# A change to a kernel

A Trainium2 kernel in raw Bass. Each change is traced through the code before it is run; then its result is given, and at the end why.

## The inputs

From the reference program:

~~~python
kernel_name = 'mk_hybrid_d2_jaxref_r8_2f08df'
~~~

The reference program's inputs, by name, type and shape:

~~~text
L0_attn_a_hidden_states: float32 [1, 1024, 256]
L0_attn_a_Wq: float32 [256, 256]
L0_attn_a_bq: float32 [256]
L0_attn_a_Wk: float32 [256, 256]
L0_attn_a_bk: float32 [256]
L0_attn_a_Wv: float32 [256, 256]
L0_attn_a_bv: float32 [256]
L0_attn_a_Wo: float32 [256, 256]
L0_attn_a_bo: float32 [256]
L0_attn_a_truth_gate: float32 [1]
L0_attn_a_balance_gate: float32 [1]
L0_attn_a_order_gate: float32 [1]
L0_attn_a_justice_gate: float32 [1]
L0_attn_a_harmony_gate: float32 [1]
L0_attn_b_Wq: float32 [256, 192]
L0_attn_b_Wk: float32 [256, 192]
L0_attn_b_Wv: float32 [256, 384]
L0_attn_b_Wa: float32 [256, 6]
L0_attn_b_Wb: float32 [256, 6]
L0_attn_b_Wg: float32 [256, 384]
L0_attn_b_Wo: float32 [384, 256]
L0_attn_b_conv_wq: float32 [192, 4]
L0_attn_b_conv_wk: float32 [192, 4]
L0_attn_b_conv_wv: float32 [384, 4]
L0_attn_b_A_log: float32 [6]
L0_attn_b_dt_bias: float32 [6]
L0_attn_b_norm_weight: float32 [64]
L0_ffn_W_up: float32 [1024, 256]
L0_ffn_W_gate: float32 [1024, 256]
L0_ffn_W_down: float32 [256, 1024]
L1_attn_a_key: float32 [2, 256, 256]
L1_attn_a_value: float32 [2, 256, 256]
L1_attn_a_Wqkv: float32 [768, 256]
L1_attn_a_Wproj: float32 [256, 256]
L1_attn_a_bproj: float32 [256]
L1_attn_b_Wqd: float32 [256, 64]
L1_attn_b_Wqu: float32 [64, 256]
L1_attn_b_Wqr: float32 [64, 1024]
L1_attn_b_Wkvd: float32 [256, 64]
L1_attn_b_Wku: float32 [64, 256]
L1_attn_b_Wvu: float32 [64, 256]
L1_attn_b_Wkr: float32 [256, 64]
L1_attn_b_Wo: float32 [256, 256]
L1_ffn_gate_w: float32 [8, 256]
L1_ffn_w_up: float32 [704, 256]
L1_ffn_w_gate: float32 [704, 256]
L1_ffn_w_down: float32 [256, 704]
L1_ffn_up_A: float32 [8, 16, 256]
L1_ffn_up_B: float32 [8, 704, 16]
L1_ffn_gate_A: float32 [8, 16, 256]
L1_ffn_gate_B: float32 [8, 704, 16]
L1_ffn_down_A: float32 [8, 16, 704]
L1_ffn_down_B: float32 [8, 256, 16]
~~~

## The kernel

This version passes the check below. Parts that the changes do not touch are left out, as marked.

~~~python
from contextlib import ExitStack
import numpy as np
import concourse.bass as bass
from concourse import mybir
F32 = mybir.dt.float32
BF16 = mybir.dt.bfloat16
U32 = mybir.dt.uint32
ALU = mybir.AluOpType
ACT = mybir.ActivationFunctionType
AX = mybir.AxisListType
P = 128
S = 1024
D = 256
NT = S // P
KT = D // P
HALF = 512
NH2 = S // HALF
# ... lines 18 to 21 left out
class Core:
    def __init__(self, nc, ctx):
        self.nc, self.ctx, self.n, self.sems = nc, ctx, 0, []
        self.X = self.sb("x_tokens", [P, NT, D], F32)
        self.XNT = self.sb("xn_features", [P, KT, S], F32)
# ... lines 27 to 37 left out
        self.psum = self.ps("psum", [P, 8, HALF], F32)
# ... lines 39 to 52 left out
        self.retired += self.sems
        self.sems, self.next_sems = self.next_sems, []
    def clear_retired(self):
        self.nc.clear_and_free_semaphores(self.retired)
        self.retired = []
# ... lines 58 to 68 stand in the diff
        self.xn_act, self.xn_dve, self.turned, self.taken = (
            sem(n) for n in ("xn_by_act", "xn_by_dve", "transposed", "taken"))
        self.taken_last = sem("second_features_of_last_taken") if split else None
    def stats(self, dve, t):
        dve.bn_stats(self.core.stats[:, t, :], self.core.X[:, t, :]).then_inc(self.summed, 1)
# ... lines 74 to 77 left out
    def inverse(self, dve, p):
        core, two, t = self.core, slice(2 * p, 2 * p + 2), 2 * p + 1
        dve.wait_ge(self.std_done, p + 1)
        dve.reciprocal(core.rstd[:, two], core.std[:, two]).then_inc(self.rstd_done, 1)
# ... lines 82 to 84 left out
        if p not in self.odd_by_act:
            dve.tensor_scalar(self.xn[:, t, :], core.X[:, t, :], core.mv[:, t, 0:1], core.rstd[:, t:t + 1],
                              ALU.subtract, ALU.mult).then_inc(self.xn_dve, 1)
# ... lines 88 to 112 left out
        core = self.core
# ... lines 114 to 120 left out
    def act(self, act):
        core = self.core
        def take(p):
# ... lines 124 to 128 left out
            act.activation(core.XNT[:, :, 2 * p * P:(2 * p + 2) * P],
                           core.psum[:, self.bank + p, :].rearrange("p (f n) -> p f n", f=KT), ACT.Copy).then_inc(self.taken, 1)
# ... lines 131 to 151 left out
    def pe(self, pe, p):
# ... lines 153 to 156 left out
        split = self.split and p == self.PAIRS - 1
# ... lines 158 to 167 left out
    def keep_busy(self, pe, bank, n, tiles=2):
# ... lines 169 to 171 left out
    def pe_behind(self, pe, t):
        behind = t - self.behind - 1
        if behind >= 0 and behind % 2 == 0:
            self.pe(pe, behind // 2)
        if t == NT - 1:
            for p in range(behind // 2 + 1, self.PAIRS):
# ... lines 178 to 183 left out
                elif p == self.PAIRS - 1:
                    self.keep_busy(pe, self.bank + p, self.awaited)
# ... lines 186 to 189 left out
def load_inputs(nc, core, x_dram, loads, gates, first):
    X, ident = core.X, core.ident
    zeroed, made = core.sem("ident_zeroed"), core.sem("consts_made")
    x_loaded = [core.sem(f"x_loaded_{p}") for p in range(Norm.PAIRS)]
    with ExitStack() as tmp:
        norm = Norm(core, "in", tmp, split=False)
        spare = core.sb("spare_root", [P, 1], F32, tmp)
        with nc.Block() as block:
# ... lines 198 to 220 left out
            def _(pe):
# ... lines 222 to 224 left out
                for p in range(Norm.PAIRS):
                    norm.pe(pe, p)
                    if p == 2:
                        pe.wait_ge(norm.taken, 2)
# ... lines 229 to 244 left out
class Ternary:
    HEADS_EACH, FROM = HEADS // 3, 1
    def __init__(self, core, sources, scope):
        self.core, self.sources = core, sources
# ... lines 249 to 253 left out
        core, n = self.core, KT * DE // SLICES
# ... lines 255 to 259 left out
        self.half = core.sb("half_scales", [P, 2], F32, scope)
        self.loaded = [core.sem(f"ternary_w{i}_loaded") for i in range(3)]
# ... lines 262 to 281 left out
    def pool(self, pool):
        steps = [0]
        def link(instruction):
            steps[0] += 1
            instruction.then_inc(self.total, 1)
            pool.wait_ge(self.total, steps[0])
        for i, signs in enumerate((self.ups, self.gates, self.downs)):
# ... lines 289 to 297 left out
            for j in range(SLICES):
# ... lines 299 to 306 left out
                pool.tensor_tensor(flat[:, j, :], self.high[:, j % 2, :], self.side[:, j % 2, :],
                                   ALU.subtract).then_inc(self.signed, 1)
def ternary_ffn(nc, core, tag, weights, loads, early=None):
    scale, ups, gates, downs = weights.scale, weights.ups, weights.gates, weights.downs
    X, XNT, psum = core.X, core.XNT, core.psum
# ... lines 312 to 316 left out
    with ExitStack() as tmp:
# ... lines 318 to 323 left out
        norm = Norm(core, tag, tmp, early=early)
        cols = lambda half: slice(half * HALF, (half + 1) * HALF)
        units = [(e, half) for half in range(NH2) for e in range(NE)]
        with nc.Block() as block:
# ... lines 328 to 375 left out
            def _(act):
                for half in range(NH2):
                    act.activation(XP[:, 0, 0, cols(half)], XNT[:, 0, cols(half)], ACT.Copy).then_inc(x_high, 1)
# ... lines 379 to 398 left out
            def _(dve):
                for half in range(NH2):
                    dve.tensor_copy(XP[:, 0, 1, cols(half)], XNT[:, 1, cols(half)]).then_inc(x_high_last, 1)
                    for k in range(KT):
                        dve.wait_ge((x_high, x_high_last)[k], half + 1)
                        dve.tensor_tensor(xr[:, k, cols(half)], XNT[:, k, cols(half)], XP[:, 0, k, cols(half)],
                                          ALU.subtract).then_inc(x_rest, 1)
                    for k in range(KT):
                        dve.wait_ge(x_mid, half * KT + k + 1)
                        dve.tensor_tensor(XP[:, 2, k, cols(half)], xr[:, k, cols(half)], XP[:, 1, k, cols(half)],
                                          ALU.subtract).then_inc(x_low, 1)
                for u in range(len(units) + 2):
# ... lines 411 to 418 left out
                    if 1 <= u <= len(units):
# ... lines 420 to 423 left out
                        dve.tensor_tensor(hr[:, (u - 1) % 2, :], h32[:, (u - 1) % 2, :], HP[:, 0, e, cols(half)],
                                          ALU.subtract).then_inc(h_rest, 1)
                    if u >= 2:
                        e, half = units[u - 2]
                        dve.wait_ge(h_mid, u - 1)
                        dve.tensor_tensor(HP[:, 2, e, cols(half)], hr[:, u % 2, :], HP[:, 1, e, cols(half)],
                                          ALU.subtract).then_inc(h_low, 1)
# ... lines 431 to 440 left out
def attention_heads(nc, core, tag, causal, V, O, q_max, k_max, keys, queries, shift_row, exp_kw,
                    shift_dt, out, mask=None, head_loads=None, prep=None, rope=None, aside=None):
    psum, ident = core.psum, core.ident
# ... lines 444 to 477 left out
    with ExitStack() as tmp:
# ... lines 479 to 494 left out
        with nc.Block() as block:
# ... lines 496 to 616 left out
            def _(dve):
# ... lines 618 to 637 left out
                def turned(h):
# ... lines 639 to 641 left out
                    if h >= 2:
                        t4 = o[:, 0:D].rearrange("p (b g d) -> p b g d", b=2, g=4)
                        dve.reciprocal(rc[:, h % 2, :, :], t4[:, :, :, HD]).then_inc(r_done, 1)
# ... lines 645 to 719 left out
                out.act(act, out_bank)
class HeadsOut:
    def __init__(self, core, tag, O, wo, OT, xn, bias=None, x_ready=None, wo_ready=None, next_loads=None, early=None):
        self.core, self.O, self.wo, self.OT, self.bias = core, O, wo, OT, bias
        self.x_ready, self.wo_ready, self.next_loads = x_ready, wo_ready, next_loads
# ... lines 725 to 731 stand in the diff
                                self.O[:, 4 * half + i, f * P:(f + 1) * P], self.core.ident[:])
        last.then_inc(self.turned, 1)
    def product(self, pe, t, k):
        last = pe.matmul(self.core.psum[:, t % 4, 0:D], self.OT[:, k, t * P:(t + 1) * P], self.wo[:, k, :],
                         start=(k == 0), stop=(k == KT - 1))
        if k == KT - 1:
            last.then_inc(self.ready, 1)
    def pe(self, pe, bank):
# ... lines 740 to 742 left out
        self.turn(pe, bank(0), 1, 0)
        self.product(pe, 0, 0)
        pe.wait_ge(self.first_kept_late, 1)
        self.turn(pe, bank(1), 1, 1)
# ... lines 747 to 754 left out
        self.norm.pe_behind(pe, NT - 1)
    def features(self, f, half):
        return self.OT[:, f, half * HALF:(half + 1) * HALF]
    def act(self, act, bank):
        bias = lambda f: 0.0 if self.bias is None else self.bias[:, f:f + 1]
        act.wait_ge(self.turned, 1)
        act.activation(self.features(0, 0), self.core.psum[:, bank(0), :], ACT.Identity, bias=bias(0)).then_inc(self.first_kept, 1)
        for half in range(NH2):
            act.wait_ge(self.turned, NH2 + half + 1)
            act.activation(self.features(1, half), self.core.psum[:, bank(half), :], ACT.Identity,
                           bias=bias(1)).then_inc(self.second_kept, 1)
        self.norm.act(act)
    def dve(self, dve, bank):
        X = self.core.X
        dve.wait_ge(self.turned, 2)
        if self.bias is None:
            dve.tensor_copy(self.features(0, 1), self.core.psum[:, bank(1), :]).then_inc(self.first_kept_late, 1)
# ... lines 772 to 776 left out
        for t in range(NT):
            dve.wait_ge(self.ready, t + 1)
            dve.tensor_tensor(X[:, t, :], self.core.psum[:, t % 4, 0:D], X[:, t, :], ALU.add).then_inc(self.added, 1)
# ... lines 780 to 792 left out
class Gates:
    def __init__(self, core, d):
        self.core, self.d = core, d
# ... lines 796 to 801 left out
        self.loaded, self.rows_in, self.squashed, self.steps, self.all_rows, self.scaled, self.exp_done = (
            core.sem("gates_" + n) for n in ("loaded", "rows_loaded", "exp", "sigmoid", "on_all_rows", "scales", "factor"))
# ... lines 804 to 810 left out
    def sigmoid(self, dve):
# ... lines 812 to 814 left out
        dve.reciprocal(self.two[:], self.two[:]).then_inc(self.steps, 1)
    def spread(self, pe):
        pe.wait_ge(self.steps, 2)
        pe.matmul(self.core.psum[:, 6, 0:2], self.core.ones[:], self.two[:], start=True, stop=True).then_inc(self.all_rows, 1)
# ... lines 819 to 833 left out
def attention16_early(sem, core, tag, wq_d, wk_d):
    wq, wk = (core.arena[:, a:a + KT * D].rearrange("p (k n) -> p k n", k=KT)
              for a in (PARTS_ARENA, PARTS_ARENA + KT * D))
    loaded, ready = sem(f"{tag}_wq_wk_loaded"), sem(f"{tag}_qk_projected")
# ... lines 838 to 846 left out
    def early(pe, half):
# ... lines 848 to 850 left out
def attention16(nc, core, tag, early, wv_d, wo_d, bo_d, gates, next_loads, aside=None, next_early=None):
    X, XNT, psum, ident = core.X, core.XNT, core.psum, core.ident
    sem = lambda n: core.sem(f"{tag}_{n}")
    wq, wk, first_loaded, _, _, project, qk_ready = early
    with ExitStack() as tmp:
# ... lines 856 to 858 left out
        with ExitStack() as tmp2:
# ... lines 860 to 868 left out
            loaded, pads = sem("loaded"), sem("pads_made")
# ... lines 870 to 881 left out
            def loads(sp):
                for w, w_d in ((wv, wv_d), (wo, wo_d)):
                    sp.dma_start(w[:], w_d.rearrange("(k p) n -> p k n", p=P)).then_inc(loaded, 16)
                sp.dma_start(bo[:], bo_d.rearrange("(a n) -> a n", a=1).broadcast_to([P, D])).then_inc(loaded, 16)
            class Prep:
                @staticmethod
                def bank(n, half):
# ... lines 889 to 926 left out
                def act(act, _):
                    copied = lambda n: dict(func=ACT.Copy, scale=scale_of(n)) if gates is None else dict(
                        func=ACT.Identity, bias=bias_of(n))
                    def high_of(n, half):
                        act.wait_ge(qk_ready, NH2 * half + n + 1)
                        act.activation(parts[:, ORDER[n], 0, cols(half)], Prep.bank(n, half), **copied(n)).then_inc(hi, 1)
# ... lines 933 to 935 left out
                    def keep_full(n, half):
                        act.wait_ge(qk_ready, NH2 * n + half + 1)
                        act.activation(full[:, n % 2, cols(half)], Prep.bank(n, half), **copied(n)).then_inc(full_done, 1)
# ... lines 939 to 970 left out
                def dve(dve, _):
                    for half in range(NH2):
                        for n in range(2):
# ... lines 974 to 979 left out
                            dve.scalar_tensor_tensor(rest[:, n, cols(half)], Prep.bank(n, half), by,
                                                     parts[:, ORDER[n], 0, cols(half)], op, ALU.subtract).then_inc(r1, 1)
                            dve.wait_ge(mid, j + 1)
                            dve.tensor_tensor(parts[:, ORDER[n], 2, cols(half)], rest[:, n, cols(half)],
                                              parts[:, ORDER[n], 1, cols(half)], ALU.subtract).then_inc(lo, 1)
                @staticmethod
                def pool(pool):
# ... lines 987 to 992 left out
                    else:
                        pool.wait_ge(gates.exp_done, 1)
                        pool.tensor_copy(V[:, :, :, HD], gates.factor[:].unsqueeze(2).broadcast_to([P, NT, HEADS])).then_inc(pads, 1)
                    pool.wait_ge(pads, 3)
                    pool.wait_ge(lo, FIRST)
                    for n in range(2, 4):
                        pool.wait_ge(hi, FIRST + n - 1)
                        pool.tensor_tensor(rest[:, n % 2, :], full[:, n % 2, :], parts[:, ORDER[n], 0, :],
                                           ALU.subtract).then_inc(r1, 1)
                        pool.wait_ge(mid, FIRST + n - 1)
                        pool.tensor_tensor(parts[:, ORDER[n], 2, :], rest[:, n % 2, :], parts[:, ORDER[n], 1, :],
                                           ALU.subtract).then_inc(lo, 1)
                    pool.wait_ge(loaded, 48)
                    for t in range(NT):
                        pool.tensor_tensor(X[:, t, :], X[:, t, :], bo[:], ALU.add).then_inc(bias_in, 1)
# ... lines 1008 to 1051 left out
            out = HeadsOut(core, tag, O, wo, full, rest[:].rearrange("p u n -> p (u n)").rearrange("p (t d) -> p t d", d=D),
                           bias=gates.bv if gates else None, x_ready=bias_in, next_loads=loads_after if next_loads else None,
                           early=next_early)
# ... lines 1055 to 1059 left out
def project_out(nc, core, tag, O, wo, next_loads, tiles=KT, OT=None, xn=None, bias=None):
    X, psum, ident = core.X, core.psum, core.ident
    turned, kept, ready, added = (core.sem(f"{tag}_{n}") for n in ("o_turned", "o_features", "proj", "added"))
    with ExitStack() as tmp:
        OT = core.sb("attended_features", [P, tiles, S], F32, tmp) if OT is None else OT
        norm = Norm(core, tag, tmp, xn, 1, behind=4, lagging=True)
        with nc.Block() as block:
# ... lines 1067 to 1074 left out
            def _(pe):
                for n in range(NH2 * tiles):
                    half, f = n // tiles, n % tiles
                    if n >= 4:
                        pe.wait_ge(kept, n - 3)
# ... lines 1080 to 1083 left out
                for t in range(NT):
                    pe.wait_ge(kept, tiles * (t // 4 + 1))
# ... lines 1086 to 1093 left out
            def _(act):
                for n in range(NH2 * tiles):
                    half, f = n // tiles, n % tiles
                    act.wait_ge(turned, n + 1)
                    act.activation(OT[:, f, half * HALF:(half + 1) * HALF], psum[:, n % 4, :], ACT.Identity,
                                   bias=0.0 if bias is None else bias[:, f:f + 1]).then_inc(kept, 1)
                norm.act(act)
            @block.vector
            def _(dve):
                for t in range(NT):
                    dve.wait_ge(ready, t + 1)
                    dve.tensor_tensor(X[:, t, :], psum[:, 4 + t % 4, 0:D], X[:, t, :], ALU.add).then_inc(added, 1)
# ... lines 1106 to 1109 left out
NF = FW // P
TAPS = 4
# ... lines 1112 to 1118 left out
CB = GH * (S // P) // NBT
# ... lines 1120 to 1122 left out
EA_ARENA = GH * NT * P
def gated_delta_early(core, tag, d):
# ... lines 1125 to 1127 left out
    cw = core.arena[:, EA_ARENA:EA_ARENA + NF * TAPS].rearrange("p (f t) -> p f t", t=TAPS)
    loaded = core.next_sem(tag + "_w_loaded")
    def loads(sp):
# ... lines 1131 to 1133 left out
        sp.dma_start(cw.rearrange("p f t -> p (f t)"), d["conv"]).then_inc(loaded, 16)
    return wqkv, wgab, cw, loaded, loads
def gated_delta(nc, core, tag, d, early):
# ... lines 1137 to 1139 left out
    X, XNT, psum, ident = core.X, core.XNT, core.psum, core.ident
    sem = lambda n: core.sem(f"{tag}_{n}")
    with ExitStack() as tmp:
# ... lines 1143 to 1155 left out
        with ExitStack() as mid_scope:
# ... lines 1157 to 1182 left out
            def turn_rows(dve, n):
                dve.transpose(MA[n].rearrange("p c t -> p (c t)"), AD[n][:].rearrange("p c j -> p (c j)")
                              ).then_inc(t_turned[n], 1)
# ... lines 1186 to 1219 left out
            with ExitStack() as tmp2:
# ... lines 1221 to 1224 left out
                with ExitStack() as tmp3:
                    sb3 = lambda n, shape, dt=F32: core.sb(n, shape, dt, tmp3)
                    wqkv, wgab, cw, loaded, _ = early
                    Y = PT[:].rearrange("p (f a) n -> p f (a n)", f=NF)
                    proj, tapped, conv = sem("proj"), sem("tap"), sem("conv")
                    silu, turned, kept = sem("silu"), sem("turned"), sem("kept")
# ... lines 1231 to 1241 left out
                    with nc.Block() as block:
# ... lines 1243 to 1248 left out
                        def _(pool):
                            pool.affine_select(out=tri[:], in_=core.ones_sq[:], compare_op=ALU.is_ge, fill=0.0,
                                               base=0, pattern=[[1, P]], channel_multiplier=-1).then_inc(tri_made, 1)
# ... lines 1252 to 1352 left out
                with ExitStack() as tmp3:
# ... lines 1354 to 1362 left out
                    with nc.Block() as block:
# ... lines 1364 to 1405 left out
                        def _(dve):
                            n = [0]
                            def link(i):
                                n[0] += 1
                                i.then_inc(ch, 1)
                                dve.wait_ge(ch, n[0])
# ... lines 1412 to 1448 left out
            with ExitStack() as tmp2:
# ... lines 1450 to 1452 left out
                turned, kept = sem("qk_turned"), [sem("qk_kept_even"), sem("qk_kept_odd")]
# ... lines 1454 to 1461 left out
                def of(a, b):
                    h, t = b
                    return a[:, NT * h:NT * (h + 2)].rearrange("p (a t) n -> p a t n", a=2)[:, :, t:t + 2]
# ... lines 1465 to 1565 left out
            TT = core.sb("t_inverse_transposed", [P, GH * NT, P], F32, mid_scope)
            nWT = core.sb("minus_w_features", [P, 2, S], F32, mid_scope)
            with ExitStack() as tmp2:
# ... lines 1569 to 1583 left out
                bank = lambda b, i: psum[:, 2 * (b % BANKS) + i, 0:CB * T32].rearrange("p (c n) -> p c n", n=T32)
# ... lines 1585 to 1588 left out
                BANKS = 3
# ... lines 1590 to 1617 left out
                def join(copy, b, **kw):
                    for q in (0, 2):
                        copy(TT[group(q), blk(b), group(q + 1)], bank(b, 1)[group(q)], **kw).then_inc(joined[b], 1)
                with nc.Block() as block:
# ... lines 1622 to 1755 left out
                    def _(act):
# ... lines 1757 to 1761 left out
                        def keep_x32(b):
                            act.wait_ge(x_in, b + 1)
                            for q in (1, 3):
                                act.activation(X32[group(q), b], bank(b, 0)[group(q)], ACT.Copy).then_inc(x_kept, 1)
# ... lines 1766 to 1769 left out
                        for n in range(2 * NH2):
# ... lines 1771 to 1773 left out
                            act.activation(QET[0:w, f, half * HALF:(half + 1) * HALF], psum[0:w, n, :], ACT.Copy).then_inc(qe_kept, 1)
# ... lines 1775 to 1838 left out
            with ExitStack() as tmp2:
# ... lines 1840 to 1854 left out
                with nc.Block() as block:
# ... lines 1856 to 1895 left out
                    def _(dve):
                        def mean_squares(t):
                            dve.wait_ge(squared, t + 1)
                            dve.reduce_sum(ms[:, t], sq[:, t % 2].rearrange("p (h c) -> p h c", c=GV), AX.X).then_inc(summed, 1)
                            dve.wait_ge(summed, t + 1)
                            dve.tensor_scalar(ms[:, t], ms[:, t], 1.0 / GV, RMS_EPS, ALU.mult, ALU.add).then_inc(ms_done, 1)
                        def norm_and_gate(t):
                            by_head = O[:, t].rearrange("p (h c) -> p h c", c=GV)
                            dve.wait_ge(rooted, t + 1)
                            dve.reciprocal(rr[:, t], ms[:, t]).then_inc(rr_done, 1)
# ... lines 1906 to 1952 left out
            project_out(nc, core, tag, O, wo, None, tiles=3,
                        OT=PT[:].rearrange("p c n -> p (c n)")[:, 0:3 * S].rearrange("p (f n) -> p f n", f=3),
                        xn=TT[:].rearrange("p c n -> p (c n)")[:, 0:NT * D].rearrange("p (t n) -> p t n", t=NT))
NX = 8
RANK = 16
TOPK = 2
# ... lines 1959 to 1962 left out
LAST = [slice(half * (DH % P), (half + 1) * (DH % P)) for half in range(NH2)]
assert 2 * (DH % P) == P
def routed_weights(core, d):
# ... lines 1966 to 1971 left out
    w = {"gate": take(KT, NX), "up": take(KT, DH), "gt": take(KT, DH), "upA": take(KT, P), "gtA": take(KT, P),
         "upB": take(DH), "gtB": take(DH), "down": take(NFT, D), "dnA": take(NFT, P), "dnB": take(D), "expert": take(P)}
    router_loaded, loaded = core.next_sem("router_loaded"), core.next_sem("routed_w_loaded")
    full = (NFT - 1) * P
    def loads(sp):
        sp.dma_start(w["gate"], d["gate"].rearrange("(k p) n -> p k n", p=P)).then_inc(router_loaded, 16)
        sp.dma_start(w["expert"], d["expert"]).then_inc(router_loaded, 16)
        for name in ("upA", "gtA", "up", "gt"):
            sp.dma_start(w[name], d[name].rearrange("(k p) n -> p k n", p=P)).then_inc(loaded, 16)
        for name in ("upB", "gtB", "dnB"):
            sp.dma_start(w[name], d[name]).then_inc(loaded, 16)
        for name in ("down", "dnA"):
            sp.dma_start(w[name][:, 0:NFT - 1, :], d[name][0:full, :].rearrange("(k p) n -> p k n", p=P)
                         ).then_inc(loaded, 16)
            for half in range(NH2):
                sp.dma_start(w[name][LAST[half], NFT - 1, :], d[name][full:DH, :]).then_inc(loaded, 16)
    return w, loads, router_loaded, loaded, 16 * (4 + 3 + 2 * 3)
LOGITS_BANK = 1
def logits_of(pe, core, w, t):
    for k in range(KT):
# ... lines 1992 to 2003 stand in the diff
    sem = lambda n: core.sem(f"{tag}_{n}")
    with ExitStack() as tmp:
        sb = lambda n, shape, dt=F32: core.sb(n, shape, dt, tmp)
        MASK = sb("expert_mask", [P, TOPK, S])
        CB = sb("weight_rows", [P, TOPK, S])
        H = sb("slot_hidden", [P, TOPK, NFT, S])
        MX = sb("mixed_hidden", [P, NFT, S])
        DL = sb("lora_down", [P, S])
        with ExitStack() as tmp2:
            sb2 = lambda n, shape, dt=F32: core.sb(n, shape, dt, tmp2)
            LG, m8 = sb2("logits", [P, NT, NX]), sb2("sorted", [P, NT, 8])
            ix, ixf = sb2("indices", [P, NT, 8], U32), sb2("indices_f", [P, NT, TOPK])
            pm, gm, ps_, rs = (sb2(n, [P, TOPK]) for n in ("part_max", "all_max", "part_sum", "inv_sum"))
            ev, cw = sb2("exp_top", [P, NT, TOPK]), sb2("weights", [P, NT, TOPK])
            mk = sb2("wide_rows", [P, 2, TOPK, NT, P])
            lg_in, lg_out, top, idx, ch = sem("logits"), sem("logits_kept"), sem("top"), sem("index"), sem("chain")
            pmax, gmax, dif, ex, tot, tot_in = sem("part_max"), sem("all_max"), sem("dif"), sem("exp"), sem("part_sum"), sem("total")
            wide, turned, kept = sem("wide"), sem("turned"), sem("kept")
            tot_read = sem("total_read")
            Z = sb2("lora_in", [P, 2, TOPK, S])
            sil, gc = sb2("silu", [P, 2, HALF]), sb2("gate_weighted", [P, 2, HALF])
            MD = sb2("mask_differences", [P, S])
            d1 = MD
            d_in, d_part, d_done, out_in, added = sem("d_in"), sem("d_part"), sem("d_done"), sem("out_in"), sem("added")
            norm = Norm(core, tag, tmp2, early=next_layer.early) if out_dram is None else None
            D_BANK, OUT_BANK = ((6, 7), (4, 5)), (6, 7, 4, 5)
            z_in, z_done, up_in, silu, gated, hid, mixed = (sem(n) for n in
                ("z_in", "z_done", "up_in", "silu", "gated", "hidden", "mixed"))
# ... lines 2032 to 2037 stand in the diff
                if half is None:
                    return [(LAST[h], slice(FT[f][0], DH), kept_in(h)) for h in range(NH2)]
                return [(slice(0, P), slice(FT[f][0], FT[f][0] + P), kept_in(half))]
            steps = [(0, 0)] + [s for p in range(1, NP) for s in ((p, 0), (p - 1, 1))] + [(NP - 1, 1)]
            at = {s: i for i, s in enumerate(steps)}
            with nc.Block() as block:
                @block.sync
                def _(sp):
                    if next_layer:
                        next_layer.loads(sp)
                    if out_dram is not None:
                        for p in range(NT // 2):
                            sp.wait_ge(added, 2 * p + 2)
                            sp.dma_start(out_dram[2 * p * P:(2 * p + 2) * P, :].rearrange("(t p) d -> p t d", p=P),
                                         X[:, 2 * p:2 * p + 2, :]).then_inc(core.stored, 16)
                        sp.wait_ge(core.stored, 16 * (NT // 2))
# ... lines 2054 to 2060 stand in the diff
                    def lora_in(half):
                        for j in range(2):
                            pe.wait_ge(z_done, TOPK + 1 + j)
                            for k in range(KT):
                                lora_part(half, j, k)
                    def base_part(p, j):
                        for kk in range(KT):
                            for rows, features, cols in tiles(p):
                                pe.matmul(psum[rows, 2 * (p % BUF) + j, :], w[("up", "gt")[j]][:, kk, features],
                                          XNT[:, kk, cols], start=(kk == 0), stop=False, skip_group_check=True)
                    def base(p):
                        for j in range(2):
                            base_part(p, j)
                    def turn_rows(kind, half):
                        pe.wait_ge(wide, 2 * half + kind + 1)
                        for k in range(TOPK):
                            n = TOPK * (2 * half + kind) + k
                            if n >= 2:
                                pe.wait_ge(kept, n - 1)
                            for j in range(4):
                                last = pe.transpose(psum[:, 4 + n % 2, j * P:(j + 1) * P],
                                                    mk[:, kind, k, 4 * half + j, :], ident[:])
                            last.then_inc(turned, 1)
                    if router_loaded:
# ... lines 2085 to 2108 stand in the diff
                        if (p, k) == (2, 0):
                            pe.wait_ge(kept, 2 * TOPK * NH2)
                        if k == 0 and p >= BUF:
                            pe.wait_ge(silu, at[p - BUF, 1] + 1)
                            pe.wait_ge(gated, at[p - BUF, 1] + 1)
                        if k == 0 and p >= 2:
                            base(p)
                        if f == 0:
                            pe.wait_ge(z_done, 2 * TOPK * half + 2 * (k + 1))
# ... lines 2118 to 2120 left out
                        for j, wl in enumerate(("upB", "gtB")):
                            for rows, features, cols in tiles(p):
                                last = pe.matmul(psum[rows, 2 * (p % BUF) + j, :], w[wl][:, features], Z[:, j, k, cols],
                                                 start=False, stop=True, skip_group_check=True)
                            last.then_inc(up_in, 1)
                    def lora_down(half):
                        for k in range(TOPK):
                            for f in range(NFT - 1):
                                last = pe.matmul(psum[:, D_BANK[half][k], :], w["dnA"][:, f, :],
                                                 H[:, k, f, half * HALF:(half + 1) * HALF],
# ... lines 2131 to 2137 left out
                    for k in range(TOPK):
                        for half in range(NH2):
                            last = pe.matmul(psum[:, D_BANK[half][k], :], w["dnA"][LAST[half], NFT - 1, :],
                                             H[LAST[half], k, NFT - 1, 0:HALF], start=(half == 1), stop=(half == 0),
# ... lines 2142 to 2146 left out
                    for t in range(NT):
                        bank = OUT_BANK[t % 4]
# ... lines 2149 to 2164 left out
                def _(pool):
                    pool.wait_ge(pmax, 1)
                    pool.partition_all_reduce(gm[:], pm[:], P, bass.bass_isa.ReduceOp.max).then_inc(gmax, 1)
# ... lines 2168 to 2174 left out
                def _(act):
                    act.wait_ge(dif, 1)
                    act.activation(ev[:], ev[:], ACT.Exp).then_inc(ex, 1)
                    def keep_rows(half):
                        for kind, o in enumerate((MASK, CB)):
                            for k in range(TOPK):
                                n = TOPK * (2 * half + kind) + k
                                act.wait_ge(turned, n + 1)
                                act.activation(o[:, k, half * HALF:(half + 1) * HALF], psum[:, 4 + n % 2, :],
                                               ACT.Copy).then_inc(kept, 1)
                    keep_rows(0)
                    for i, (p, k) in enumerate(steps):
# ... lines 2187 to 2191 left out
                        act.activation(sil[:, i % 2, :], psum[:, 2 * (p % BUF), :], ACT.Silu).then_inc(silu, 1)
                    if norm:
                        norm.act(act)
                @block.vector
                def _(dve):
                    c = [0]
                    def link(i):
# ... lines 2199 to 2220 stand in the diff
                                if kind:
                                    last = dve.tensor_scalar(mk[:, 1, k, t, :], core.ones_sq[:], cw[:, t, k:k + 1], None, ALU.mult)
                                else:
# ... lines 2224 to 2246 stand in the diff
                    for i, (p, k) in enumerate(steps):
                        half, f = pairs[p]
                        dve.wait_ge(up_in, 2 * i + 2)
                        for rows, _, cols in tiles(p):
                            last = dve.tensor_tensor(gc[rows, i % 2, :], psum[rows, 2 * (p % BUF) + 1, :], CB[rows, k, cols],
# ... lines 2252 to 2257 left out
                        if i == 1:
                            lora_masked(1)
                            dve.wait_ge(kept, 2 * TOPK * NH2)
                    if next_layer:
                        next_layer.rotate_weights(dve)
                    for half in range(NH2):
                        cols = slice(half * HALF, (half + 1) * HALF)
                        for k, o in enumerate((DL, d1)):
                            dve.wait_ge(d_in, 2 * half + k + 1)
                            dve.tensor_tensor(o[:, cols], psum[:, D_BANK[half][k], :], MASK[:, k, cols],
# ... lines 2268 to 2270 left out
                    for t in range(NT):
                        dve.wait_ge(out_in, t + 1)
                        dve.tensor_tensor(X[:, t, :], psum[:, OUT_BANK[t % 4], 0:D], X[:, t, :], ALU.add).then_inc(added, 1)
                        if norm:
                            dve.wait_ge(added, t + 1)
                            norm.dve(dve, t)
# ... lines 2277 to 2282 left out
class LatentEarly:
    def __init__(self, core, tag, d, scope):
        self.core, self.d = core, d
# ... lines 2286 to 2289 left out
        self.loaded, self.l_in = core.next_sem(tag + "_first_loaded"), core.next_sem(tag + "_l_in")
# ... lines 2291 to 2311 left out
    def early(self, pe, half):
        pe.wait_ge(self.loaded, 96)
        self.latents(pe, half)
def latent_attention(nc, core, tag, d, early, next_loads, next_early):
    X, XNT, psum, ident = core.X, core.XNT, core.psum, core.ident
# ... lines 2317 to 2319 left out
    with ExitStack() as tmp:
# ... lines 2321 to 2323 left out
        with ExitStack() as tmpA:
# ... lines 2325 to 2336 left out
            loaded, masks_made, pads = sem("loaded"), sem("masks_made"), sem("pads_made")
# ... lines 2338 to 2619 left out
            out = HeadsOut(core, tag, O, wo, qT, kT[:].rearrange("p f n -> p (f n)").rearrange("p (t d) -> p t d", d=D),
                           wo_ready=wo_loaded, early=next_early)
# ... lines 2622 to 2627 left out
def build(nc, a, out):
    with ExitStack() as ctx:
        core = Core(nc, ctx)
        of = lambda prefix: {k[2:]: a[k] for k in a if k.startswith(prefix)}
# ... lines 2632 to 2638 left out
        delta = gated_delta_early(core, "gd", of("g_"))
        ternary_ffn(nc, core, "f0", ternary, delta[-1])
        core.layer_done()
        gated_delta(nc, core, "gd", of("g_"), delta)
        core.layer_done()
        early = attention16_early(core.next_sem, core, "ac", a["c_wq"], a["c_wk"])
        ternary_ffn(nc, core, "f1", ternary, early[3], early[4])
        ternary_scope.close()
# ... lines 2647 to 2659 stand in the diff
    c = np.ascontiguousarray
    i = {k: np.asarray(v) for k, v in inputs.items()}
    a = {
        "x": c(i["L0_attn_a_hidden_states"][0]),
        "a_wq": c(i["L0_attn_a_Wq"].T), "a_wk": c(i["L0_attn_a_Wk"].T), "a_wv": c(i["L0_attn_a_Wv"].T),
# ... lines 2665 to 2716 left out
~~~

## The check

Each version is built for the chip and then run in the instruction-level simulator with its race detector on. The run must end, and the outputs must be finite and agree with the reference within bounds. A version can fail by a data race, a semaphore race, a deadlock, NaN or inf, wrong values, a read of memory that it has not written, or a refusal by the build. The simulator fills memory that was never written with NaN and refuses most reads of bytes that still belong to an earlier tile.

## Change 1, to the kernel above

~~~diff
--- before.py
+++ after.py
@@ -58,11 +58,11 @@
 class Norm:
     PAIRS = NT // 2
     def __init__(self, core, tag, scope, room=None, awaited=2, early=None, behind=3, bank=0,
-                 lagging=False, fill=(0, 0), afterwards=None, split=True):
+                 lagging=False, fill=(0, 0), afterwards=None, split=True, odd_by_act=0):
         self.core, sem, self.awaited, self.early, self.behind = core, lambda n: core.sem(f"{tag}_next_{n}"), awaited, early, behind
         self.bank, self.lagging, self.fill, self.afterwards, self.split = bank, lagging, fill, afterwards, split
         self.other = 0 if lagging else 1
-        self.odd_by_act = range(2 if lagging else 0)
+        self.odd_by_act = range(odd_by_act)
         self.xn = core.sb("xn", [P, NT, D], F32, scope) if room is None else room
         self.summed, self.mv_done, self.std_done, self.rstd_done, self.shift_done = (
             sem(n) for n in ("summed", "mean_var", "std", "rstd", "shift"))
@@ -725,7 +725,8 @@
         self.turned, self.first_kept, self.first_kept_late, self.second_kept, self.ready, self.added = (
             core.sem(f"{tag}_{n}") for n in ("o_turned", "first_features_kept", "first_features_kept_late",
                                              "second_features_kept", "proj", "added"))
-        self.norm = Norm(core, tag, None, xn, 1, behind=NT - 1, bank=4, lagging=True, fill=(2, 3), afterwards=early)
+        self.norm = Norm(core, tag, None, xn, 1, behind=NT - 1, bank=4, lagging=True, fill=(2, 3), afterwards=early,
+                         odd_by_act=2)
     def turn(self, pe, bank, f, half):
         for i in range(4):
             last = pe.transpose(self.core.psum[:, bank, i * P:(i + 1) * P],
@@ -1992,12 +1993,14 @@
         last = pe.matmul(core.psum[:, LOGITS_BANK, t * NX:(t + 1) * NX], core.XNT[:, k, t * P:(t + 1) * P],
                          w["gate"][:, k, :], start=(k == 0), stop=(k == KT - 1))
     return last
-def routed_early(core, w, router_loaded):
+EARLY_LORA_BANK = 2
+def lora_early(core, w, loaded=None, all_loaded=None):
     def early(pe, half):
-        if router_loaded:
-            pe.wait_ge(router_loaded, 32)
-        for t in range(4 * half, 4 * half + 4):
-            logits_of(pe, core, w, t)
+        if loaded:
+            pe.wait_ge(loaded, all_loaded)
+        for k in range(KT):
+            pe.matmul(core.psum[:, EARLY_LORA_BANK, :], w["upA"][:, k, :], core.XNT[:, k, half * HALF:(half + 1) * HALF],
+                      start=(k == 0), stop=(k == KT - 1))
     return early
 def routed_ffn(nc, core, tag, w, router_loaded, loaded, all_loaded, next_layer, out_dram=None):
     X, XNT, psum, ident = core.X, core.XNT, core.psum, core.ident
@@ -2032,6 +2035,7 @@
             mask_diff = sem("mask_difference")
             pairs = [(half, f) for half in range(NH2) for f in range(NFT - 1)] + [(None, NFT - 1)]
             NP, BUF = len(pairs), 3
+            LORA_BANK = ((EARLY_LORA_BANK, 2 * BUF + 1), (2 * BUF, 2 * BUF + 1))
             kept_in = lambda half: slice(0, HALF) if half is None else slice(half * HALF, (half + 1) * HALF)
             def tiles(p):
                 half, f = pairs[p]
@@ -2054,7 +2058,7 @@
                 @block.tensor
                 def _(pe):
                     def lora_part(half, j, k):
-                        last = pe.matmul(psum[:, 2 * BUF + j, :], w[("upA", "gtA")[j]][:, k, :],
+                        last = pe.matmul(psum[:, LORA_BANK[half][j], :], w[("upA", "gtA")[j]][:, k, :],
                                          XNT[:, k, half * HALF:(half + 1) * HALF], start=(k == 0), stop=(k == KT - 1))
                         if k == KT - 1:
                             last.then_inc(z_in, 1)
@@ -2085,24 +2089,25 @@
                         pe.wait_ge(router_loaded, 32)
                     if loaded:
                         pe.wait_ge(loaded, all_loaded)
-                    lora_part(0, 0, 0)
-                    for t in range(4, NT):
-                        last = logits_of(pe, core, w, t)
-                    last.then_inc(lg_in, 1)
-                    for n in range(1, 2 * KT):
-                        lora_part(0, n // KT, n % KT)
+                    for half in range(NH2):
+                        for t in range(4 * half, 4 * half + 4):
+                            last = logits_of(pe, core, w, t)
+                        last.then_inc(lg_in, 1)
+                        lora_part(0, 1, half)
+                    base_part(0, 0)
+                    turn_rows(0, 0)
                     pe.wait_ge(tot, 1)
                     pe.matmul(psum[:, 3, 0:TOPK], core.ones_sq[:], ps_[:], start=True, stop=True).then_inc(tot_in, 1)
-                    base_part(0, 0)
-                    turn_rows(0, 0)
-                    pe.wait_ge(lg_out, 1)
+                    pe.wait_ge(lg_out, 2)
                     base_part(0, 1)
-                    turn_rows(1, 0)
                     for p, k in steps:
                         half, f = pairs[p]
                         if (p, k) == (1, 0):
+                            pe.wait_ge(z_done, 2 * TOPK - 1)
+                            base_part(1, 0)
+                            turn_rows(1, 0)
                             pe.wait_ge(tot_read, 1)
-                            base(1)
+                            base_part(1, 1)
                             turn_rows(0, 1)
                             turn_rows(1, 1)
                             lora_in(1)
@@ -2199,22 +2204,21 @@
                         c[0] += 1
                         i.then_inc(ch, 1)
                         dve.wait_ge(ch, c[0])
-                    dve.wait_ge(lg_in, 1)
-                    dve.tensor_copy(LG[:].rearrange("p t n -> p (t n)"), psum[:, LOGITS_BANK, 0:NT * NX]).then_inc(lg_out, 1)
-                    dve.wait_ge(lg_out, 1)
-                    for t in range(NT):
-                        dve.max(m8[:, t, :], LG[:, t, :]).then_inc(top, 1)
-                    dve.wait_ge(top, NT)
-                    dve.reduce_max(pm[:], m8[:, :, 0:TOPK].rearrange("p t k -> p k t"), AX.X).then_inc(pmax, 1)
-                    for t in range(NT):
-                        dve.max_index(ix[:, t, :], m8[:, t, :], LG[:, t, :]).then_inc(idx, 1)
-                    dve.wait_ge(idx, NT)
-                    dve.wait_ge(gmax, 1)
-                    dve.tensor_tensor(ev[:], m8[:, :, 0:TOPK], gm[:].unsqueeze(1).broadcast_to([P, NT, TOPK]),
-                                      ALU.subtract).then_inc(dif, 1)
-                    link(dve.tensor_copy(ixf[:], ix[:, :, 0:TOPK]))
-                    dve.wait_ge(ex, 1)
-                    dve.reduce_sum(ps_[:], ev[:].rearrange("p t k -> p k t"), AX.X).then_inc(tot, 1)
+                    def top_two(half):
+                        tiles_of = slice(4 * half, 4 * half + 4)
+                        dve.wait_ge(lg_in, half + 1)
+                        dve.tensor_copy(LG[:, tiles_of, :].rearrange("p t n -> p (t n)"),
+                                        psum[:, LOGITS_BANK, 4 * half * NX:4 * (half + 1) * NX]).then_inc(lg_out, 1)
+                        dve.wait_ge(lg_out, half + 1)
+                        for t in range(4 * half, 4 * half + 4):
+                            dve.max(m8[:, t, :], LG[:, t, :]).then_inc(top, 1)
+                        dve.wait_ge(top, 4 * (half + 1))
+                        if half:
+                            dve.reduce_max(pm[:], m8[:, :, 0:TOPK].rearrange("p t k -> p k t"), AX.X).then_inc(pmax, 1)
+                        for t in range(4 * half, 4 * half + 4):
+                            dve.max_index(ix[:, t, :], m8[:, t, :], LG[:, t, :]).then_inc(idx, 1)
+                        dve.wait_ge(idx, 4 * (half + 1))
+                        link(dve.tensor_copy(ixf[:, tiles_of, :], ix[:, tiles_of, 0:TOPK]))
                     def spread(kind, half):
                         for k in range(TOPK):
                             for t in range(4 * half, 4 * half + 4):
@@ -2224,23 +2228,34 @@
                                     last = dve.tensor_scalar(mk[:, 0, k, t, :], w["expert"], ixf[:, t, k:k + 1], ALPHA,
                                                              ALU.is_equal, ALU.mult)
                         last.then_inc(wide, 1)
+                    top_two(0)
                     spread(0, 0)
-                    dve.wait_ge(tot_in, 1)
-                    dve.reciprocal(rs[:], psum[:, 3, 0:TOPK]).then_inc(tot_read, 1)
-                    dve.wait_ge(tot_read, 1)
-                    link(dve.tensor_tensor(cw[:], ev[:], rs[:].unsqueeze(1).broadcast_to([P, NT, TOPK]), ALU.mult))
-                    spread(1, 0)
+                    top_two(1)
+                    dve.wait_ge(gmax, 1)
+                    dve.tensor_tensor(ev[:], m8[:, :, 0:TOPK], gm[:].unsqueeze(1).broadcast_to([P, NT, TOPK]),
+                                      ALU.subtract).then_inc(dif, 1)
+                    dve.wait_ge(ex, 1)
+                    dve.reduce_sum(ps_[:], ev[:].rearrange("p t k -> p k t"), AX.X).then_inc(tot, 1)
+                    def weigh():
+                        dve.wait_ge(tot_in, 1)
+                        dve.reciprocal(rs[:], psum[:, 3, 0:TOPK]).then_inc(tot_read, 1)
+                        dve.wait_ge(tot_read, 1)
+                        link(dve.tensor_tensor(cw[:], ev[:], rs[:].unsqueeze(1).broadcast_to([P, NT, TOPK]), ALU.mult))
                     def lora_masked(half):
                         cols = slice(half * HALF, (half + 1) * HALF)
-                        dve.wait_ge(kept, 2 * TOPK * half + TOPK)
-                        dve.tensor_tensor(MD[:, cols], MASK[:, 1, cols], MASK[:, 0, cols], ALU.subtract).then_inc(mask_diff, 1)
-                        dve.wait_ge(mask_diff, half + 1)
                         for k, m in enumerate((MASK[:, 0, cols], MD[:, cols])):
+                            dve.wait_ge(kept, 2 * TOPK * half + k + 1)
+                            if k:
+                                dve.tensor_tensor(m, MASK[:, 1, cols], MASK[:, 0, cols], ALU.subtract).then_inc(mask_diff, 1)
+                                dve.wait_ge(mask_diff, half + 1)
                             for j in range(2):
-                                dve.wait_ge(z_in, 2 * half + j + 1)
-                                dve.tensor_tensor(Z[:, j, k, cols], psum[:, 2 * BUF + j, :], m, ALU.mult
+                                if half or j:
+                                    dve.wait_ge(z_in, 2 * half + j)
+                                dve.tensor_tensor(Z[:, j, k, cols], psum[:, LORA_BANK[half][j], :], m, ALU.mult
                                                   ).then_inc(z_done, 1)
                     lora_masked(0)
+                    weigh()
+                    spread(1, 0)
                     for kind in range(2):
                         spread(kind, 1)
                     dve.wait_ge(kept, 2 * TOPK)
@@ -2647,13 +2662,13 @@
         core.layer_done()
         routed, routed_loads, *routed_sems = routed_weights(core, of("r_"))
         attention16(nc, core, "ac", early, a["c_wv"], a["c_wo"], a["c_bo"], None, routed_loads,
-                    next_early=routed_early(core, routed, routed_sems[0]))
+                    next_early=lora_early(core, routed, *routed_sems[1:]))
         core.layer_done()
         with ExitStack() as latent_scope:
             early = LatentEarly(core, "la", of("m_"), latent_scope)
             routed_ffn(nc, core, "r0", routed, *routed_sems, early)
             core.layer_done()
-            latent_attention(nc, core, "la", of("m_"), early, None, routed_early(core, routed, None))
+            latent_attention(nc, core, "la", of("m_"), early, None, lora_early(core, routed))
         core.layer_done()
         routed_ffn(nc, core, "r1", routed, None, None, 0, None, out)
 def lay_out(inputs):
~~~

### Trace

1. The hunks, in order.
- Norm and HeadsOut: `odd_by_act` becomes a parameter. HeadsOut passes 2. `project_out` (lagging=True) passes nothing and goes from range(2) to range(0). Touches `xn_act`, `xn_dve`.
- `lora_early` replaces `routed_early`: the previous block's PE writes PSUM bank 2 from `upA` and XNT, behind `loaded`, instead of early logits in bank 1.
- `LORA_BANK` = ((2, 7), (6, 7)), as BUF = 3. `lora_part` writes bank `LORA_BANK[half][j]`.
- PE of `routed_ffn`: logits of both halves go to bank 1, and `lg_in` is incremented twice. `lora_part(0, 1, half)` goes to bank 7. `turn_rows`, the total matmul (bank 3) and `base_part(1, ·)` are reordered, with new waits on `lg_out` and `z_done`.
- DVE: `top_two(half)`, `weigh()`, a reworked `lora_masked`; counts of `lg_in`, `lg_out`, `top`, `idx`, `kept`, `z_in`, `wide`.
- `build`: passes `loaded, all_loaded` to `lora_early`.

2. Bank 1, PE stream. `logits_of` writes `psum[:, LOGITS_BANK, t * NX:(t + 1) * NX]` with NX = 8, KT = 2.
- half 0: t = 0..3, columns 0:32, eight matmuls; the last raises `lg_in` to 1.
- `lora_part(0, 1, 0)`: one matmul into bank 7, start=True, no increment.
- half 1: t = 4..7, columns 32:64 of bank 1; `lg_in` to 2.
- `lora_part(0, 1, 1)`: bank 7, stop=True, `z_in` to 1.
Neither `logits_of` nor `lora_part` holds a wait in the printed lines. The first waits after the loop are `wide` in `turn_rows(0, 0)`, then `tot`, then `pe.wait_ge(lg_out, 2)`.

3. Bank 1, DVE stream. `top_two(0)` runs `dve.wait_ge(lg_in, half + 1)` with value 1 and then copies `psum[:, LOGITS_BANK, 0:32]` on all 128 partitions, raising `lg_out` to 1. Is this read ordered against the PE's writes of columns 32:64? The read starts once `lg_in` is 1. The PE's half 1 matmuls follow one bank 7 matmul and wait for nothing; no `pe.wait_ge(lg_out, 1)` stands between the halves, and the DVE does not wait for `lg_in` 2 before its first copy. The two accesses are unordered in both directions. The bytes are disjoint (0:128 and 128:256 of a 2 KiB row), but bank and all four quadrants are the same. The Trainium skill, page "PSUM — Partial Sum Buffer", states that a TensorE write and a VectorE read on one bank and quadrant at once raise the collision error even at disjoint columns, and that the guard must be by bank and quadrant, not by address. The old code had one `lg_in` increment after the last logits matmul and one copy of 0:64, so the read followed every write. The 512-column matmul between the halves is only a delay, not an ordering. Finding: an unordered PE write and DVE read on bank 1, present in the first instructions of the r0 block.

4. Later use of bank 1. `base_part(0, 1)` writes bank 2·0+1 = 1 behind `pe.wait_ge(lg_out, 2)`, which both copies have to raise. That write is ordered. Each logits group opens with start=True and closes before the next opens, so cleared written-bits touch only finished groups whose data stays.

5. Bank 2, the early product. Who writes it before `lora_masked(0)` reads it with j = 0 and no `z_in` wait? `lora_early`, in the previous block. The caller of `afterwards` is left out, so the half it receives is not printed; the old `routed_ffn` computed only t = 4..7 itself, which shows the early call supplied half 0. The read follows `kept` ≥ 1, which follows a `turn_rows(0, 0)` transpose, later in the PE program than the early matmuls. The Trainium skill, page "PSUM — Partial Sum Buffer", says matmuls start and complete in program order, so the write has landed. In HeadsOut, `product` uses banks t % 4, so bank 2 for t = 2 and 6, read by the DVE before `added`. The waits before `afterwards` and the use of `fill=(2, 3)` are left out. The wait value is 16·13 = 208, matching 4 + 3 + 2·3 DMAs on `loaded`.

6. Reuse of banks 2 and 3. `base_part(1, 0)` writes bank 2 behind `pe.wait_ge(z_done, 2 * TOPK - 1)` = 3. `z_done` counts (k0,j0)=1, (k0,j1)=2, (k1,j0)=3, (k1,j1)=4; both bank 2 reads lie within 3. `base_part(1, 1)` writes bank 3 behind `tot_read` 1, the reciprocal that reads it. `lora_in(1)` waits 3 for bank 6 and 4 for bank 7; the last bank 7 read is number 4. All three writes are guarded.

7. `z_in`. Increments: 1 for (0,1), 2 for (1,0), 3 for (1,1). Waits `2 * half + j`: 1, 2, 3. They match. The two k matmuls into bank 7 have bank 1 groups between them, whose start clears only bank 1, so the accumulation holds.

8. `wide`, `turned`, `kept`. DVE order: spread(0,0)=1, (1,0)=2, (0,1)=3, (1,1)=4, as `2 * half + kind + 1` expects. PE still turns in order n = 0,1, then 2,3, then 4..7. `lora_masked(0)` waits `kept` 1 for MASK[0] and 2 for MASK[1]; half 1 waits 5 and 6, which are n = 4 and 5. `spread(0, 0)` reads `ixf` rows 0..3, written and linked in `top_two(0)`. `reduce_max` waits `top` 8, covering all of `m8`.

9. Deadlock? DVE raises `tot` before `lora_masked(0)`, needing only `lg_in` 2, `gmax` and `ex`. `dif` comes before the DVE needs `kept`, so ACT's exp before `keep_rows(0)` is free. PE: `turn_rows(0, 0)` needs `wide` 1, available after `top_two(0)`; the total matmul gives `tot_in` before step (0,0). Step (0,0) waits `z_done` 2, and step (1,0) waits 3, then `wide` 2, which follows `weigh()` needing `tot_in` only. ACT's `keep_rows(0)` completes n = 2,3 after `turn_rows(1, 0)` and before its first silu; `turn_rows(0, 1)` needs `kept` 3 and 4 from there. `keep_rows(1)` is placed in left-out lines. The printed waits form no cycle.

10. `odd_by_act` in `project_out`. With range(0), `inverse` writes every odd tile of `xn` on the DVE. The matching ACT code and the PE's waits on `xn_act` and `xn_dve` are left out. `self.other` still depends on `lagging`; its use is left out too.

11. Weighing. Counts of `z_in`, `z_done`, `wide` and `kept` agree, values are unchanged in the printed lines, and no cycle appears. The one fault shown is step 3: the DVE copy of bank 1 columns 0:32 and the PE's logits into columns 32:64 of the same bank have no semaphore between them on any schedule. It arises at the head of `routed_ffn` r0. The doubt is whether the detector works by bank or by byte; by byte the version would pass. The check counts a PSUM bank conflict as a data race, so the forecast is a data race on bank 1.

Verdict before the run: it fails with a data race (chance of passing: 30 in 100).

### Result

The version failed with a data race.

~~~text
PsumBankConflict: PSUM bank conflict (core 0): DVE READ(psum) and the earlier PE WRITE(psum) both use PSUM bank 1, partitions 0-31, and nothing orders them: the earlier instruction is PE instruction #7453 and engine DVE is only synchronized with PE instructions through #7444.
Prior Instruction I-14478 :  PE Matmult out=[dt.float32@psum_set+568:[[4096, 128], [1, 8]]] in=[dt.float32@arena_12_set+8:[[7440, 128], [1, 8]], dt.float32@xn_features_2_set+1920:[[2048, 128], [1, 128]]] start_tensor_calc=False stop_tensor_calc=True tile_size=(128, 128) tile_position=(0, 0)  update:S[r0_logits_413]++1
Current Instruction I-14941 : DVE TensorCopy wait:S[r0_logits_413]>=1 out=[dt.float32@logits_402_set:[[64, 128], [1, 32]]] in=[dt.float32@psum_set+512:[[4096, 128], [1, 32]]]  update:S[r0_logits_kept_414]++1
~~~

## Trying a fix

Step 3 found it. PE #7453 is the t = 7 logits matmul (`psum_set+568`, bank 1); DVE I-14941 copies from +512 knowing PE only through #7444, the last half-0 logits matmul. Half 1 must wait for `lg_out` 1, which keeps the split and needs no other bank.

~~~diff
--- before.py
+++ after.py
@@ -2091,4 +2091,6 @@
                         pe.wait_ge(loaded, all_loaded)
                     for half in range(NH2):
+                        if half:
+                            pe.wait_ge(lg_out, 1)
                         for t in range(4 * half, 4 * half + 4):
                             last = logits_of(pe, core, w, t)
~~~

The half-1 logits now follow the first copy, and the second copy still follows `lg_in` 2. The first copy needs only `lg_in` 1, so no cycle arises; `lg_out` reaches 2 only after the new wait. The remaining counts and bank reuses hold in steps 4 to 8. The risk is a hidden fault in the early bank 2 product or left-out lines, including the second use of `routed_ffn`. Chance of passing: 87 in 100.

The patched version passed the check.

The run confirms that ordering the half 1 logits after the first copy clears the race, and the patch cures it; it was not run on a chip. It gives up the overlap of that copy with these logits; `lora_part(0, 1, 0)` may still overlap it. "Half 1 must wait for `lg_out` 1" is too strong: a separate bank would also separate the accesses. The other hunks passed together, so none is proven alone.

## Why change 1 failed

The rule, in the Trainium skill page "PSUM — Partial Sum Buffer": two engines on one bank and quadrant need ordering even at disjoint columns. In the original kernel, `last.then_inc(lg_in, 1)` came once, after t = 7, so the single copy followed every logits write. By that page, an overlap on a chip raises PSUM_COLLISION and can give the reader wrong data; whether the timing overlaps there was not run.

The trace in hindsight. Step 3 decided it, built on the PE listing of step 2. The result settles the doubt of step 11: for two engines in PSUM the detector goes by bank and partitions, not by byte. Steps 5, 9 and 10 rested partly on left-out lines (the caller of `afterwards`, `keep_rows(1)`, the waits on `xn_act` and `xn_dve`). The patched version keeps those changes, so the early bank 2 product, the reordered waits and range(0) in `project_out` raise nothing in the simulator. The trace named no second fault, and the run showed none.

To carry over. When a PSUM result is split so that its first part is read while PE still writes the next part, check that the parts lie in different banks or quadrants, or that a semaphore orders the read against the later matmuls; disjoint columns of one bank do not separate them.
